# A change to a kernel

A Trainium2 kernel in raw Bass. Each change is traced through the code before it is run; then its result is given, and at the end why.

## The kernel

This version passes the check below.

~~~python
import concourse.bass as bass
from concourse import mybir
from contextlib import ExitStack
BATCH, FIELDS, DIM, CIN = 1024, 39, 16, 128
DENSE, HID1, HID2 = 16, 512, 256
P = 128
PAIR = 2
PAIRS = BATCH // (P * PAIR)
COLS = 512
CHUNK_B = COLS // DIM
TILE_CHUNKS = P // CHUNK_B
CHUNKS = PAIR * TILE_CHUNKS
PAIR_B = PAIR * P
BLOCKS = COLS // P
BLOCK_B = P // DIM
GW = FIELDS + 1
SPLIT = 3
SR = SPLIT * FIELDS
SHIFTS = [(0, 17, 12), (6, 5, 38), (7, 35, 28), (14, 22, 14), (10, 16, 28)]
PRODUCTS = [(0, 1), (0, 2), (1, 2), (0, 3), (1, 3), (1, 4), (2, 4)]
REPS, PRODS = len(SHIFTS), len(PRODUCTS)
KEPT = 3
USED_BY = [sum(s <= r for _, s in PRODUCTS) for r in range(REPS)]
HALVED = [0, 2, 3, 4, 6]
WHOLE = [i for i in range(PRODS) if i not in HALVED]
NH, NW = len(HALVED), len(WHOLE)
NEAR = [(15, 20), (29, 33), (2, 4), (5, 7)]
NEAR_FIELDS = [f for run in NEAR for f in range(*run)]
NEAR_ROWS = 125
TENSOR = {"usual": "C0 C1 R1+1 R2+1 T0-1 C2 C3 G0-1 R3+1 S0 G1-1 C4 R4+1 S1 C5 C6 G2-1 E0 R0+2 G3-1"}
SCALAR = {"usual": "K1+1 K2+1 V0-1 H0+1 G0-1 H2+1 S0 H3+1 G1-1 H4+1 S1 X0 H6+1 G2-1 K0+2 G3-1"}
VECTOR = {"usual": "P0+1 P1+1 P2+1 L0+1 P3+1 L2+1 P4+1 P5+1 L3+1 P6+1 L4+1 S0 L6+1 D0"}
CIN2_STEP = 1
TENSOR["cin2"] = "C0 C1 R1+1 R2+1 T0-1 C2 C3 R3+1 C4 R4+1 S0 G0-1 G1-1 C5 C6 G2-1 E0 R0+2 G3-1"
SCALAR["cin2"] = "K1+1 K2+1 V0-1 H0+1 H2+1 H3+1 H4+1 H6+1 S0 G0-1 G1-1 X0 G2-1 K0+2 G3-1"
LATE_STEP = TILE_CHUNKS - 1
TENSOR["before late"] = TENSOR["usual"].replace("R0+2 ", "")
SCALAR["before late"] = SCALAR["usual"].replace("K0+2 ", "")
VECTOR["before late"] = VECTOR["usual"].replace("S0 D0", "D0 S0")
TENSOR["late"] = "C0 C1 T0-1 C2 G0-1 G1-1 C3 S0 C4 C5 S1 R0+1 R1+1 G2-1 R2+1 E0 C6 G3-1 R3+1 R4+1 R0+2"
SCALAR["late"] = "V0-1 G0-1 G1-1 S0 S1 K0+1 K1+1 G2-1 K2+1 X0 H0+1 G3-1 H2+1 H3+1 H4+1 K0+2 H6+1"
def some(count):
    return not isinstance(count, int) or count > 0
def exists(k):
    return not isinstance(k, int) or 0 <= k < PAIRS * CHUNKS
def operations(orders, p, c):
    k, kind = p * CHUNKS + c, "usual"
    if some(p):
        kind = "cin2" if c == CIN2_STEP else kind
    else:
        kind = {LATE_STEP - 1: "before late", LATE_STEP: "late"}.get(c, kind)
    for word in orders.get(kind, orders["usual"]).split():
        offset = int(word[2:] or 0)
        if word[0] == "S" or exists(k + offset):
            yield word[0], int(word[1]), k + offset, c + offset
def rows(q):
    return bass.ds(q * PAIR_B, PAIR_B)
def shared_use(p, c, s):
    if c == CHUNKS - 2 or c == (2 if some(p) else LATE_STEP):
        tile = p * PAIR + c // TILE_CHUNKS + 1
        if not isinstance(tile, int) or tile < PAIR * PAIRS:
            return "prep", s, tile
    elif some(p):
        kind, blocks = {CIN2_STEP: ("cin2", [0]), 3: ("top1", [0, 1]), 4: ("top1", [2, 3]), 5: ("top2", [0, 1]),
                        7: ("top3", [0])}.get(c, ("none", []))
        if s < len(blocks):
            return kind, blocks[s], p - 1
    return "none", 0, p
TAIL_AT = {"cin2": 0, "top1": 1, "top2": 1 + HID1 // P, "top3": 1 + HID1 // P + HID2 // P}
PREP, TAIL = 2, 1 + HID1 // P + HID2 // P + 1
def build(nc, ids, ids_t, row_numbers, near_per_row, tables, sel, ident, block_mask, w0a, w0b, w1, dense_t, wt1, b1, wt2, b2, wt3, out):
    fp32, fp32r, bf16, i32 = mybir.dt.float32, mybir.dt.float32r, mybir.dt.bfloat16, mybir.dt.int32
    ALU, ACT = mybir.AluOpType, mybir.ActivationFunctionType
    M1, M2 = HID1 // P, HID2 // P
    ctx = ExitStack()
    with ctx:
        def sb(name, shape, dt=fp32):
            return ctx.enter_context(nc.sbuf_tensor(name, shape, dt))
        def pb(name, shape, dt=fp32):
            return ctx.enter_context(nc.psum_tensor(name, shape, dt))
        def sem(name):
            return ctx.enter_context(nc.semaphore(name))
        ids_all = sb("ids_all", [P, PAIR * PAIRS, FIELDS], i32)
        ids_tile = sb("ids_tile", [P, PAIR, FIELDS], i32)
        emb = sb("emb", [P, PAIR, FIELDS, DIM])
        parts = sb("parts", [P, DIM, SPLIT, FIELDS], bf16)
        parts_t = sb("parts_t", [SR, PAIR, P, DIM], bf16)
        kept = sb("kept", [SR, 2, KEPT, COLS])
        prod_hi = sb("prod_hi", [SR, 2, NH, COLS], fp32r)
        prod_lo = sb("prod_lo", [SR, 2, NH, COLS], fp32r)
        prod = sb("prod", [SR, 2, NW, COLS])
        x1 = sb("x1", [P, 2, COLS])
        x1_t = sb("x1_t", [P, 2, BLOCKS, CIN])
        emb_diag = sb("emb_diag", [P, 2, BLOCKS, BLOCK_B, GW])
        gram = sb("gram", [P, GW, PAIR_B])
        z12 = sb("z12", [P, 2, PAIR_B])
        room = gram[:, :, :].rearrange("p m b -> p (m b)")
        staging = room[0:SR, :]
        w0 = staging[:, 0:PRODS * CIN].rearrange("p (i o) -> p i o", o=CIN)
        w0_b = staging[:, PRODS * CIN:2 * PRODS * CIN].rearrange("p (i o) -> p i o", o=CIN)
        sel_f = staging[:, 2 * PRODS * CIN:2 * PRODS * CIN + REPS * SR].rearrange("p (r j) -> p r j", j=SR)
        near_room = room[0:NEAR_ROWS, 2 * PRODS * CIN + REPS * SR:]
        near_max, n_near = max(near_per_row), len(NEAR_FIELDS)
        sizes = [n_near * near_max * DIM, 2 * near_max * P, n_near * P]
        ends = [sum(sizes[:i]) for i in range(4)]
        near = near_room[:, ends[0]:ends[1]].rearrange("p (t j d) -> p t j d", t=n_near, d=DIM)
        one_hot = near_room[:, ends[1]:ends[2]].rearrange("p (a j b) -> p a j b", a=2, b=P)
        near_ids = near_room[:, ends[2]:ends[3]].rearrange("p (t b) -> p t b", b=P)
        near_ids_int = sb("near_ids_int", [NEAR_ROWS, n_near, P], i32)
        row_sb = sb("row_sb", [NEAR_ROWS, n_near, near_max])
        dense_sb = sb("dense_sb", [DENSE, BATCH])
        h1 = sb("h1", [P, M1, PAIR_B])
        h2 = sb("h2", [P, M2, PAIR_B])
        y_sb = sb("y_sb", [1, BATCH])
        sel_b = sb("sel_b", [SR, REPS, SR], bf16)
        id_f = sb("id_f", [P, P])
        id_b = sb("id_b", [P, P], bf16)
        mask = sb("mask", [P, BLOCK_B])
        w0_hi = sb("w0_hi", [SR, NH, CIN], fp32r)
        w0_lo = sb("w0_lo", [SR, NH, CIN], fp32r)
        w0_whole = sb("w0_whole", [SR, NW, CIN])
        w1_sb = sb("w1_sb", [P, FIELDS, CIN])
        wt1_z = sb("wt1_z", [P, 2, HID1])
        wt1_d = sb("wt1_d", [DENSE, HID1])
        b1_sb = sb("b1_sb", [P, M1])
        wt2_sb = sb("wt2_sb", [P, M1, HID2])
        b2_sb = sb("b2_sb", [P, M2])
        wt3_sb = sb("wt3_sb", [P, M2])
        rep_ps = [pb(f"rep_ps{i}", [P, COLS]) for i in range(2)]
        prod_ps = [pb(f"prod_ps{i}", [P, COLS]) for i in range(2)]
        x1_ps = pb("x1_ps", [P, COLS])
        x1_t_ps = pb("x1_t_ps", [P, BLOCKS, CIN])
        gram_ps = pb("gram_ps", [P, COLS])
        misc_ps = pb("misc_ps", [P, COLS])
        emb_t_ps = misc_ps[:, 0:BLOCKS * P].rearrange("p (q r) -> p q r", r=P)
        near_ps = prod_ps[1][:, 0:len(NEAR_FIELDS) * DIM].rearrange("p (t d) -> p t d", d=DIM)
        block_ps = [t[:, 0:BLOCK_B * GW] for t in (gram_ps, x1_t_ps[:, :, :].rearrange("p q o -> p (q o)"))]
        tail_ps = [misc_ps[:, 0:PAIR_B], gram_ps[:, 0:PAIR_B]]
        parts_ps = misc_ps[:, :].bitcast(bf16)\
            .rearrange("p (d b) -> p d b", b=P)
        HALF_D = DIM // PREP
        def is_last(q):
            return isinstance(q, int) and q == PAIRS - 1
        def tail_bank(kind, m, q):
            return tail_ps[(TAIL_AT[kind] + m) % 2 if is_last(q) else 0]
        ids_loaded, sel_loaded, id_loaded, mask_loaded = (sem(n) for n in (
            "ids_loaded", "sel_loaded", "id_loaded", "mask_loaded"))
        w0_loaded, w1_loaded, top_loaded = sem("w0_loaded"), sem("w1_loaded"), sem("top_loaded")
        y_stored = sem("y_stored")
        near_ids_loaded, near_loaded, row_loaded = sem("near_ids_loaded"), sem("near_loaded"), sem("row_loaded")
        near_ids_ready, one_hot_ready = sem("near_ids_ready"), sem("one_hot_ready")
        near_picked, near_copied = sem("near_picked"), sem("near_copied")
        gathered_first = sem("gathered_first")
        ids_copied = sem("ids_copied")
        gathering = sem("gathering")
        gathered = [sem(f"gathered{h}") for h in range(PAIR)]
        sel_ready, w0_ready = sem("sel_ready"), sem("w0_ready")
        diag_ones = sem("diag_ones")
        split_steps = sem("split_steps")
        parts_turned = sem("parts_turned")
        parts_t_ready = sem("parts_t_ready")
        rep_ready = sem("rep_ready")
        rep_copied = sem("rep_copied")
        prod_ready = sem("prod_ready")
        hi_ready, lo_ready = sem("hi_ready"), sem("lo_ready")
        x1_ready, x1_copied = sem("x1_ready"), sem("x1_copied")
        x1_turned, emb_turned = sem("x1_turned"), sem("emb_turned")
        x1_t_copied, diag_ready = sem("x1_t_copied"), sem("diag_ready")
        gram_ready, gram_copied = sem("gram_ready"), sem("gram_copied")
        tail_ready, tail_copied = sem("tail_ready"), sem("tail_copied")
        block = ctx.enter_context(nc.Block())
        @block.sync
        def _(sp):
            sp.dma_start(ids_all[:, :, :], ids.rearrange("(t p) f -> p t f", p=P)).then_inc(ids_loaded, 16)
            t = 0
            for f0, f1 in NEAR:
                sp.dma_start(near_ids_int[:, t:t + f1 - f0, :],
                             ids_t[None, f0:f1, 0:P].broadcast_to([NEAR_ROWS, f1 - f0, P])).then_inc(near_ids_loaded, 16)
                t += f1 - f0
            sp.dma_start(row_sb[:, :, :], row_numbers).then_inc(row_loaded, 16)
            for t, f in enumerate(NEAR_FIELDS):
                sp.dma_start(near[:, t, 0:near_per_row[t], :],
                             tables[f].rearrange("(p j) d -> p j d", p=NEAR_ROWS)).then_inc(near_loaded, 16)
            sp.dma_start(id_f[:, :], ident).then_inc(id_loaded, 16)
            sp.dma_start(sel_f[:, :, :], sel).then_inc(sel_loaded, 16)
            sp.dma_start(w0[:, :, :], w0a).then_inc(w0_loaded, 16)
            sp.dma_start(w0_b[:, :, :], w0b).then_inc(w0_loaded, 16)
            sp.dma_start(mask[:, :], block_mask).then_inc(mask_loaded, 16)
            sp.dma_start(w1_sb[:, :, :], w1.rearrange("(m n) o -> n m o", n=CIN)).then_inc(w1_loaded, 16)
            sp.dma_start(wt1_z[:, :, :],
                         wt1[0:2 * P, :].rearrange("(k p) n -> p k n", p=P)).then_inc(top_loaded, 16)
            sp.dma_start(wt1_d[:, :], wt1[2 * P:2 * P + DENSE, :]).then_inc(top_loaded, 16)
            sp.dma_start(wt2_sb[:, :, :], wt2.rearrange("(k p) n -> p k n", p=P)).then_inc(top_loaded, 16)
            sp.dma_start(b1_sb[:, :], b1).then_inc(top_loaded, 16)
            sp.dma_start(b2_sb[:, :], b2).then_inc(top_loaded, 16)
            sp.dma_start(wt3_sb[:, :], wt3).then_inc(top_loaded, 16)
            sp.dma_start(dense_sb[:, :], dense_t).then_inc(top_loaded, 16)
            sp.wait_ge(tail_copied, TAIL * PAIRS)
            sp.dma_start(out.rearrange("b a -> a b"), y_sb[:, :]).then_inc(y_stored, 16)
            sp.wait_ge(y_stored, 16)
        @block.gpsimd
        def _(pool):
            pool.wait_ge(ids_loaded, 16)
            def gather(p, h, first):
                if not first:
                    pool.wait_ge(split_steps, 4 * (p * PAIR - PAIR + h + 1))
                src = ids_all[:, h, :] if first else ids_all[:, bass.ds(p * PAIR + h, 1), :]\
                    .rearrange("p a f -> p (a f)")
                nc.gpsimd.tensor_copy(ids_tile[:, h, :], src).then_inc(ids_copied, 1)
                pool.wait_ge(ids_copied, p * PAIR + h + 1)
                pool.sem_inc(gathering, 1)
                for f in range(FIELDS):
                    if first and h == 0 and f in NEAR_FIELDS:
                        continue
                    pool.indirect_dma_start(emb[:, h, f, :], None, tables[f],
                                            bass.IndirectOffsetOnAxis(ap=ids_tile[:, h, f:f + 1], axis=0)
                                            ).then_inc(gathered_first if first and h == 0 else gathered[h], 16)
            for h in range(PAIR):
                gather(0, h, True)
            with pool.Fori(1, PAIRS) as p:
                for h in range(PAIR):
                    gather(p, h, False)
        @block.vector
        def _(dve):
            def split(tile, h):
                base = 4 * tile
                if some(tile):
                    dve.wait_ge(gathered[h], 16 * FIELDS // PAIR * (tile + h))
                else:
                    dve.wait_ge(near_copied, len(NEAR))
                    dve.wait_ge(gathered_first, 16 * (FIELDS - len(NEAR_FIELDS)))
                if some(tile):
                    dve.wait_ge(parts_turned, PREP * tile)
                e = emb[:, h, :, :].rearrange("p f d -> p d f")
                nc.vector.tensor_copy(parts[:, :, 0, :], e).then_inc(split_steps, 1)
                dve.wait_ge(split_steps, base + 1)
                nc.vector.tensor_tensor(e, e, parts[:, :, 0, :], ALU.subtract).then_inc(split_steps, 1)
                dve.wait_ge(split_steps, base + 2)
                nc.vector.tensor_copy(parts[:, :, 1, :], e).then_inc(split_steps, 1)
                dve.wait_ge(split_steps, base + 3)
                nc.vector.tensor_tensor(parts[:, :, 2, :], e, parts[:, :, 1, :], ALU.subtract
                                        ).then_inc(split_steps, 1)
            def multiply(k, c, i):
                a, r = PRODUCTS[i]
                if i == 0 or PRODUCTS[i - 1][1] != r:
                    dve.wait_ge(rep_ready, k * REPS + r + 1)
                    dve.wait_ge(rep_copied, k * KEPT + min(r + 1, KEPT))
                if i in HALVED:
                    n = HALVED.index(i)
                    if some(k * NH + n - 1):
                        dve.wait_ge(lo_ready, k * NH + n - 1)
                    dst = prod_ps[(c * NH + n) % 2][0:SR, :]
                else:
                    n = WHOLE.index(i)
                    if n == 0 and some(k - 1):
                        dve.wait_ge(x1_ready, k - 1)
                    dst = prod[:, c % 2, n, :]
                nc.vector.tensor_tensor(dst, kept[:, c % 2, a, :], rep_ps[(c * REPS + r) % 2][0:SR, :],
                                        ALU.mult).then_inc(prod_ready, 1)
            def low_part(k, c, i):
                n = HALVED.index(i)
                dve.wait_ge(hi_ready, k * NH + n + 1)
                nc.vector.tensor_tensor(prod_lo[:, c % 2, n, :], prod_ps[(c * NH + n) % 2][0:SR, :],
                                        prod_hi[:, c % 2, n, :].bitcast(fp32), ALU.subtract).then_inc(lo_ready, 1)
            def diagonal(k, c):
                dve.wait_ge(emb_turned, k + 1)
                if some(k - 1):
                    dve.wait_ge(gram_ready, (k - 1) * BLOCKS)
                e = emb_t_ps[:, :, None, 0:FIELDS].broadcast_to([P, BLOCKS, BLOCK_B, FIELDS])
                m = mask[:, None, :, None].broadcast_to([P, BLOCKS, BLOCK_B, FIELDS])
                nc.vector.tensor_tensor(emb_diag[:, c % 2, :, :, 0:FIELDS], e, m, ALU.mult).then_inc(diag_ready, 1)
            def step(p, c):
                for what, i, k_of, c_of in operations(VECTOR, p, c):
                    if what == "P":
                        multiply(k_of, c_of, i)
                    elif what == "L":
                        low_part(k_of, c_of, i)
                    elif what == "D":
                        diagonal(k_of, c_of)
                    elif shared_use(p, c + 1, 0)[0] == "prep":
                        split(shared_use(p, c + 1, 0)[2], ((c + 1) // TILE_CHUNKS + 1) % PAIR)
            dve.wait_ge(near_ids_loaded, 16 * len(NEAR))
            nc.vector.tensor_copy(near_ids, near_ids_int[:, :, :]).then_inc(near_ids_ready, 1)
            dve.wait_ge(near_ids_ready, 1)
            dve.wait_ge(row_loaded, 16)
            for t, n in enumerate(near_per_row):
                if t >= 2:
                    dve.wait_ge(near_picked, t - 1)
                nc.vector.tensor_tensor(one_hot[:, t % 2, 0:n, :],
                                        near_ids[:, t, None, :].broadcast_to([NEAR_ROWS, n, P]),
                                        row_sb[:, t, 0:n, None].broadcast_to([NEAR_ROWS, n, P]),
                                        ALU.is_equal).then_inc(one_hot_ready, 1)
            dve.wait_ge(mask_loaded, 16)
            for c in range(2):
                nc.vector.tensor_copy(emb_diag[:, c, :, :, FIELDS],
                                      mask[:, None, :].broadcast_to([P, BLOCKS, BLOCK_B])).then_inc(diag_ones, 1)
            dve.wait_ge(w0_loaded, 32)
            nc.vector.tensor_tensor(w0[:, :, :], w0[:, :, :], w0_b[:, :, :], ALU.add).then_inc(w0_ready, 1)
            dve.wait_ge(w0_ready, 1)
            for n, i in enumerate(HALVED):
                nc.vector.tensor_copy(w0_hi[:, n, :], w0[:, i, :]).then_inc(w0_ready, 1)
            for n, i in enumerate(WHOLE):
                nc.vector.tensor_copy(w0_whole[:, n, :], w0[:, i, :]).then_inc(w0_ready, 1)
            dve.wait_ge(w0_ready, 1 + PRODS)
            for n, i in enumerate(HALVED):
                nc.vector.tensor_tensor(w0_lo[:, n, :], w0[:, i, :], w0_hi[:, n, :].bitcast(fp32),
                                        ALU.subtract).then_inc(w0_ready, 1)
            split(0, 0)
            for c in range(-2, CHUNKS):
                step(0, c)
            with dve.Fori(1, PAIRS - 1) as p:
                for c in range(CHUNKS):
                    step(p, c)
            for c in range(CHUNKS):
                step(PAIRS - 1, c)
        @block.scalar
        def _(act):
            def copy_rep(k, c, r):
                act.wait_ge(rep_ready, k * REPS + r + 1)
                if r == 0 and some(k - 1):
                    act.wait_ge(prod_ready, (k - 1) * PRODS)
                    act.wait_ge(emb_turned, k - 1)
                nc.scalar.copy(kept[:, c % 2, r, :], rep_ps[(c * REPS + r) % 2][0:SR, :]).then_inc(rep_copied, 1)
            def high_part(k, c, i):
                n = HALVED.index(i)
                act.wait_ge(prod_ready, k * PRODS + i + 1)
                if n == 0 and some(k - 1):
                    act.wait_ge(x1_ready, k - 1)
                nc.scalar.copy(prod_hi[:, c % 2, n, :], prod_ps[(c * NH + n) % 2][0:SR, :]).then_inc(hi_ready, 1)
            def copy_x1(k, c):
                act.wait_ge(x1_ready, k + 1)
                if some(k - 1):
                    act.wait_ge(x1_turned, k - 1)
                nc.scalar.copy(x1[:, c % 2, :], x1_ps[:, :]).then_inc(x1_copied, 1)
            def copy_x1_t(k, c):
                act.wait_ge(x1_turned, k + 1)
                if some(k - 1):
                    act.wait_ge(gram_ready, (k - 1) * BLOCKS)
                nc.scalar.copy(x1_t[:, c % 2, :, :], x1_t_ps[:, :, :]).then_inc(x1_t_copied, 1)
            def copy_gram(k, c, q):
                act.wait_ge(gram_ready, k * BLOCKS + q + 1)
                b0 = (c % CHUNKS) * CHUNK_B + q * BLOCK_B
                nc.scalar.copy(gram[:, :, b0:b0 + BLOCK_B],
                               block_ps[q % 2].rearrange("p (b m) -> p m b", m=GW)).then_inc(gram_copied, 1)
            def prep(tile, h, g):
                act.wait_ge(parts_turned, tile * PREP + g + 1)
                nc.scalar.copy(parts_t[:, h, :, g * HALF_D:(g + 1) * HALF_D],
                               parts_ps[0:SR, :, :].rearrange("p d b -> p b d")).then_inc(parts_t_ready, 1)
            def cin2(q):
                act.wait_ge(tail_ready, q * TAIL + 1)
                nc.scalar.copy(z12[:, 0, :], gram[:, FIELDS, :])
                nc.scalar.copy(z12[:, 1, :], tail_bank("cin2", 0, q)).then_inc(tail_copied, 1)
                act.wait_ge(tail_copied, q * TAIL + 1)
            def relu(q, dst, bias, kind, m):
                act.wait_ge(tail_ready, q * TAIL + TAIL_AT[kind] + m + 1)
                nc.scalar.activation(dst[:, m, :], tail_bank(kind, m, q), ACT.Relu,
                                     bias=bias[:, m:m + 1]).then_inc(tail_copied, 1)
            def result(q):
                act.wait_ge(tail_ready, (q + 1) * TAIL)
                nc.scalar.copy(y_sb[0:1, rows(q)], tail_bank("top3", 0, q)[0:1, :]).then_inc(tail_copied, 1)
            def from_shared(kind, m, q, h):
                if kind == "prep":
                    prep(q, h, m)
                elif kind == "cin2":
                    cin2(q)
                elif kind == "top1":
                    relu(q, h1, b1_sb, kind, m)
                elif kind == "top2":
                    relu(q, h2, b2_sb, kind, m)
                elif kind == "top3":
                    result(q)
            def step(p, c):
                for what, i, k_of, c_of in operations(SCALAR, p, c):
                    if what == "K":
                        copy_rep(k_of, c_of, i)
                    elif what == "H":
                        high_part(k_of, c_of, i)
                    elif what == "X":
                        copy_x1(k_of, c_of)
                    elif what == "V":
                        copy_x1_t(k_of, c_of)
                    elif what == "G":
                        copy_gram(k_of, c_of, i)
                    elif what == "S":
                        from_shared(*shared_use(p, c, i), (c // TILE_CHUNKS + 1) % PAIR)
            act.wait_ge(sel_loaded, 16)
            nc.scalar.copy(sel_b[:, :, :], sel_f[:, :, :]).then_inc(sel_ready, 1)
            act.wait_ge(id_loaded, 16)
            nc.scalar.activation(id_b[:, :], id_f[:, :], ACT.Relu).then_inc(sel_ready, 1)
            act.wait_ge(top_loaded, 7 * 16)
            act.wait_ge(near_picked, len(NEAR_FIELDS))
            t = 0
            for f0, f1 in NEAR:
                nc.scalar.copy(emb[:, 0, f0:f1, :], near_ps[:, t:t + f1 - f0, :]).then_inc(near_copied, 1)
                t += f1 - f0
            for g in range(PREP):
                prep(0, 0, g)
            for c in range(-2, CHUNKS):
                step(0, c)
            with act.Fori(1, PAIRS - 1) as p:
                for c in range(CHUNKS):
                    step(p, c)
            for c in range(CHUNKS + 1):
                step(PAIRS - 1, c)
            cin2(PAIRS - 1)
            for m in range(M1):
                relu(PAIRS - 1, h1, b1_sb, "top1", m)
            for m in range(M2):
                relu(PAIRS - 1, h2, b2_sb, "top2", m)
            result(PAIRS - 1)
        @block.tensor
        def _(pe):
            def replicate(k, c, r):
                if r >= 2:
                    pe.wait_ge(rep_copied, k * KEPT + r - 1)
                    if r > 2:
                        pe.wait_ge(prod_ready, k * PRODS + USED_BY[r - 2])
                elif some(k):
                    pe.wait_ge(prod_ready, (k - 1) * PRODS + USED_BY[r + 3])
                b0 = (c % TILE_CHUNKS) * CHUNK_B
                rhs = parts_t[:, (c // TILE_CHUNKS) % PAIR, b0:b0 + CHUNK_B, :].rearrange("p b d -> p (b d)")
                nc.tensor.matmul(rep_ps[(c * REPS + r) % 2][0:SR, :], sel_b[:, r, :], rhs,
                                 start=True, stop=True).then_inc(rep_ready, 1)
            def cin1(k, c, i):
                if i == 0 and some(k):
                    pe.wait_ge(x1_copied, k)
                start, stop = i == 0, i == PRODS - 1
                if i in WHOLE:
                    n = WHOLE.index(i)
                    pe.wait_ge(prod_ready, k * PRODS + i + 1)
                    mm = nc.tensor.matmul(x1_ps[:, :], w0_whole[:, n, :], prod[:, c % 2, n, :], start=start, stop=stop)
                else:
                    n = HALVED.index(i)
                    pe.wait_ge(lo_ready, k * NH + n + 1)
                    hi, lo = prod_hi[:, c % 2, n, :], prod_lo[:, c % 2, n, :]
                    nc.tensor.matmul(x1_ps[:, :], w0_hi[:, n, :], hi, start=start, stop=False)
                    nc.tensor.matmul(x1_ps[:, :], w0_hi[:, n, :], lo, start=False, stop=False)
                    mm = nc.tensor.matmul(x1_ps[:, :], w0_lo[:, n, :], hi, start=False, stop=stop)
                if i == PRODS - 1:
                    mm.then_inc(x1_ready, 1)
            def turn_x1(k, c):
                pe.wait_ge(x1_copied, k + 1)
                if some(k):
                    pe.wait_ge(gram_copied, k * BLOCKS)
                for q in range(BLOCKS):
                    mm = nc.tensor.transpose(x1_t_ps[:, q, :], x1[:, c % 2, q * P:(q + 1) * P], id_f[:, :])
                mm.then_inc(x1_turned, 1)
            def turn_emb(k, c):
                pe.wait_ge(rep_copied, k * KEPT + 1)
                if some(k):
                    pe.wait_ge(diag_ready, k)
                for q in range(BLOCKS):
                    mm = nc.tensor.transpose(emb_t_ps[:, q, 0:SR], kept[:, c % 2, 0, q * P:(q + 1) * P],
                                             id_f[0:SR, 0:SR])
                mm.then_inc(emb_turned, 1)
            def gram_block(k, c, q):
                if q == 0:
                    pe.wait_ge(x1_t_copied, k + 1)
                    pe.wait_ge(diag_ready, k + 1)
                if q != 1 and some(k * BLOCKS + q - 1):
                    pe.wait_ge(gram_copied, k * BLOCKS + q - 1)
                nc.tensor.matmul(block_ps[q % 2], x1_t[:, c % 2, q, :],
                                 emb_diag[:, c % 2, q, :, :].rearrange("p b m -> p (b m)"),
                                 start=True, stop=True).then_inc(gram_ready, 1)
            def prep(tile, h, g):
                if g == 0:
                    pe.wait_ge(split_steps, 4 * (tile + 1))
                else:
                    pe.wait_ge(parts_t_ready, tile * PREP + g)
                for d in range(HALF_D):
                    mm = nc.tensor.transpose(parts_ps[0:SR, d, :],
                                             parts[:, g * HALF_D + d, :, :].rearrange("p s f -> p (s f)"), id_b[:, :])
                mm.then_inc(parts_turned, 1)
            def cin2(q):
                pe.wait_ge(gram_copied, (q + 1) * (CHUNKS * BLOCKS))
                for m in range(FIELDS):
                    mm = nc.tensor.matmul(tail_bank("cin2", 0, q), w1_sb[:, m, :], gram[:, m, :],
                                          start=(m == 0), stop=(m == FIELDS - 1))
                mm.then_inc(tail_ready, 1)
            def tail_start(q, kind, m):
                at = TAIL_AT[kind] + m
                pe.wait_ge(tail_copied, q * TAIL + (at - 1 if is_last(q) and at > 1 else at))
                return tail_bank(kind, m, q)
            def tail_input(q, kind, j):
                if is_last(q):
                    pe.wait_ge(tail_copied, q * TAIL + TAIL_AT[kind] + j + 1)
            def top1(q, m):
                o, cols = tail_start(q, "top1", m), slice(m * P, (m + 1) * P)
                nc.tensor.matmul(o, wt1_z[:, 0, cols], z12[:, 0, :], start=True, stop=False)
                nc.tensor.matmul(o, wt1_z[:, 1, cols], z12[:, 1, :], start=False, stop=False)
                nc.tensor.matmul(o, wt1_d[:, cols], dense_sb[:, rows(q)], start=False, stop=True).then_inc(tail_ready, 1)
            def top2(q, m):
                o = tail_start(q, "top2", m)
                for j in range(M1):
                    tail_input(q, "top1", j)
                    mm = nc.tensor.matmul(o, wt2_sb[:, j, m * P:(m + 1) * P], h1[:, j, :],
                                          start=(j == 0), stop=(j == M1 - 1))
                mm.then_inc(tail_ready, 1)
            def top3(q):
                o = tail_start(q, "top3", 0)
                for j in range(M2):
                    tail_input(q, "top2", j)
                    mm = nc.tensor.matmul(o[0:1, :], wt3_sb[:, j:j + 1], h2[:, j, :],
                                          start=(j == 0), stop=(j == M2 - 1))
                mm.then_inc(tail_ready, 1)
            def to_shared(kind, m, q, h):
                if kind == "prep":
                    prep(q, h, m)
                elif kind == "cin2":
                    cin2(q)
                elif kind == "top1":
                    top1(q, m)
                elif kind == "top2":
                    top2(q, m)
                elif kind == "top3":
                    top3(q)
            def wait_copied(kind, m, q, h):
                if kind == "prep":
                    pe.wait_ge(parts_t_ready, q * PREP + m + 1)
                elif kind != "none":
                    pe.wait_ge(tail_copied, q * TAIL + TAIL_AT[kind] + m + 1)
            def step(p, c):
                k, h = p * CHUNKS + c, (c // TILE_CHUNKS + 1) % PAIR
                for what, i, k_of, c_of in operations(TENSOR, p, c):
                    if what == "R":
                        if i == 0 and c_of % TILE_CHUNKS == 0:
                            pe.wait_ge(parts_t_ready, (p * PAIR + c_of // TILE_CHUNKS + 1) * PREP)
                        replicate(k_of, c_of, i)
                    elif what == "C":
                        cin1(k_of, c_of, i)
                    elif what == "T":
                        turn_x1(k_of, c_of)
                    elif what == "E":
                        for s in (0, 1):
                            wait_copied(*shared_use(p, c, s), h)
                        turn_emb(k_of, c_of)
                    elif what == "G":
                        gram_block(k_of, c_of, i)
                    elif what == "S" and shared_use(p, c, i)[0] != "none":
                        if i == 0:
                            pe.wait_ge(diag_ready, k)
                        to_shared(*shared_use(p, c, i), h)
            pe.wait_ge(near_loaded, 16 * len(NEAR_FIELDS))
            for t, n in enumerate(near_per_row):
                pe.wait_ge(one_hot_ready, t + 1)
                for j in range(n):
                    mm = nc.tensor.matmul(near_ps[:, t, :], one_hot[:, t % 2, j, :], near[:, t, j, :],
                                          start=(j == 0), stop=(j == n - 1))
                mm.then_inc(near_picked, 1)
            pe.wait_ge(sel_ready, 2)
            for g in range(PREP):
                prep(0, 0, g)
            pe.wait_ge(w0_ready, 1 + PRODS + NH)
            pe.wait_ge(diag_ones, 2)
            pe.wait_ge(w1_loaded, 16)
            pe.wait_ge(top_loaded, 7 * 16)
            for c in range(-2, CHUNKS):
                step(0, c)
            with pe.Fori(1, PAIRS - 1) as p:
                for c in range(CHUNKS):
                    step(p, c)
            for c in range(CHUNKS + 1):
                step(PAIRS - 1, c)
            cin2(PAIRS - 1)
            for m in range(M1):
                top1(PAIRS - 1, m)
            for m in range(M2):
                top2(PAIRS - 1, m)
            top3(PAIRS - 1)
def product_layout(np):
    none = FIELDS * FIELDS
    ab = np.full((SR, PRODS), none)
    ba = np.full((SR, PRODS), none)
    seen = set()
    for i, (r, s) in enumerate(PRODUCTS):
        for j in range(3):
            for m in range(FIELDS):
                a, b = (m + SHIFTS[r][j]) % FIELDS, (m + SHIFTS[s][j]) % FIELDS
                if (min(a, b), max(a, b)) in seen:
                    continue
                seen.add((min(a, b), max(a, b)))
                ab[j * FIELDS + m, i] = a * FIELDS + b
                if a != b:
                    ba[j * FIELDS + m, i] = b * FIELDS + a
    assert len(seen) == FIELDS * (FIELDS + 1) // 2
    return ab, ba
def kernel(**inputs):
    import numpy as np
    import concourse.bacc as bacc
    from concourse.bass_utils import run_bass_kernel_spmd
    nc = bacc.Bacc("TRN2", target_bir_lowering=False, num_devices=1)
    sel = np.zeros((SR, REPS, SR), np.float32)
    for r, shifts in enumerate(SHIFTS):
        for j in range(3):
            for m in range(FIELDS):
                for part in range(SPLIT):
                    sel[part * FIELDS + (m + shifts[j]) % FIELDS, r, j * FIELDS + m] = 1.0
    ident = np.eye(P, dtype=np.float32)
    block_mask = np.zeros((P, BLOCK_B), np.float32)
    for b in range(BLOCK_B):
        block_mask[b * DIM:(b + 1) * DIM, b] = 1.0
    w0 = np.concatenate([inputs["L0_rec_W0"], np.zeros((1, CIN), np.float32)])
    ab, ba = product_layout(np)
    near_per_row = [inputs[f"tbl_{f}"].shape[0] // NEAR_ROWS for f in NEAR_FIELDS]
    row_numbers = np.full((NEAR_ROWS, len(NEAR_FIELDS), max(near_per_row)), -1, np.float32)
    for t, n in enumerate(near_per_row):
        row_numbers[:, t, 0:n] = np.arange(NEAR_ROWS * n).reshape(NEAR_ROWS, n)
    arrays = {
        "ids": np.ascontiguousarray(inputs["ids"]), "ids_t": np.ascontiguousarray(inputs["ids"].T),
        "row_numbers": row_numbers,
        **{f"tbl_{f}": np.ascontiguousarray(inputs[f"tbl_{f}"]) for f in range(FIELDS)},
        "sel": sel, "ident": ident, "block_mask": block_mask,
        "w0a": w0[ab], "w0b": w0[ba],
        "w1": np.ascontiguousarray(inputs["L0_rec_W1"]),
        "dense_t": np.ascontiguousarray(inputs["dense_ctx"].T),
        "wt1": np.ascontiguousarray(inputs["W_top1"]),
        "b1": np.ascontiguousarray(inputs["b_top1"].reshape(-1, P).T),
        "wt2": np.ascontiguousarray(inputs["W_top2"]),
        "b2": np.ascontiguousarray(inputs["b_top2"].reshape(-1, P).T),
        "wt3": np.ascontiguousarray(inputs["W_top3"].reshape(-1, P).T),
    }
    ap = {n: nc.dram_tensor(n, a.shape, mybir.dt.from_np(a.dtype), kind="ExternalInput").ap()
          for n, a in arrays.items()}
    out = nc.dram_tensor("y", (BATCH, 1), mybir.dt.float32, kind="ExternalOutput").ap()
    build(nc, ap["ids"], ap["ids_t"], ap["row_numbers"], near_per_row, [ap[f"tbl_{f}"] for f in range(FIELDS)], ap["sel"], ap["ident"], ap["block_mask"],
          ap["w0a"], ap["w0b"], ap["w1"], ap["dense_t"], ap["wt1"], ap["b1"], ap["wt2"], ap["b2"], ap["wt3"], out)
    return run_bass_kernel_spmd(nc, [arrays], core_ids=[0]).results[0]["y"]
~~~

## The check

Each version is built for the chip and then run in the instruction-level simulator with its race detector on. The run must end, and the outputs must be finite and agree with the reference within bounds. A version can fail by a data race, a semaphore race, a deadlock, NaN or inf, wrong values, a read of memory that it has not written, or a refusal by the build. The simulator fills memory that was never written with NaN and refuses most reads of bytes that still belong to an earlier tile. The race detector takes semaphore waits and drains, with what follows from them, as order. Queue order serves between TensorE's matmuls and transposes, except in the row-tile case below; on another engine it does not order a compute instruction's write after an earlier compute instruction's read, whatever the distance. It also counts as data races, when nothing orders them, two engines on one PSUM bank and 32-partition quadrant, reads included; two matmuls from different row tiles of one tiling mode into one bank and quadrant; and two Pool instructions in which different Q7 cores both read or both write the same 16 partitions, the cores being counted from each operand's start partition. A wait on an engine's compute instruction covers its earlier compute instructions. Most reads of SBUF or PSUM bytes last written under another tensor's name are refused, padding included.

## Change 1, to the kernel above

~~~diff
--- before.py
+++ after.py
@@ -24,9 +24,13 @@
 HALVED = [0, 2, 3, 4, 6]
 WHOLE = [i for i in range(PRODS) if i not in HALVED]
 NH, NW = len(HALVED), len(WHOLE)
-NEAR = [(15, 20), (29, 33), (2, 4), (5, 7)]
+NEAR = [(15, 20), (2, 4), (29, 33), (5, 7)]
 NEAR_FIELDS = [f for run in NEAR for f in range(*run)]
+NEAR_RUNS = [(f0, f1, sum(b - a for a, b in NEAR[:r])) for r, (f0, f1) in enumerate(NEAR)]
+NEAR_HALF = 7
+assert all(t + f1 - f0 <= NEAR_HALF or t >= NEAR_HALF for f0, f1, t in NEAR_RUNS)
 NEAR_ROWS = 125
+ONE_HOTS = 6
 TENSOR = {"usual": "C0 C1 R1+1 R2+1 T0-1 C2 C3 G0-1 R3+1 S0 G1-1 C4 R4+1 S1 C5 C6 G2-1 E0 R0+2 G3-1"}
 SCALAR = {"usual": "K1+1 K2+1 V0-1 H0+1 G0-1 H2+1 S0 H3+1 G1-1 H4+1 S1 X0 H6+1 G2-1 K0+2 G3-1"}
 VECTOR = {"usual": "P0+1 P1+1 P2+1 L0+1 P3+1 L2+1 P4+1 P5+1 L3+1 P6+1 L4+1 S0 L6+1 D0"}
@@ -101,17 +105,18 @@
         sel_f = staging[:, 2 * PRODS * CIN:2 * PRODS * CIN + REPS * SR].rearrange("p (r j) -> p r j", j=SR)
         near_room = room[0:NEAR_ROWS, 2 * PRODS * CIN + REPS * SR:]
         near_max, n_near = max(near_per_row), len(NEAR_FIELDS)
-        sizes = [n_near * near_max * DIM, 2 * near_max * P, n_near * P]
+        sizes = [n_near * near_max * DIM, ONE_HOTS * near_max * P // 2, n_near * P]
         ends = [sum(sizes[:i]) for i in range(4)]
         near = near_room[:, ends[0]:ends[1]].rearrange("p (t j d) -> p t j d", t=n_near, d=DIM)
-        one_hot = near_room[:, ends[1]:ends[2]].rearrange("p (a j b) -> p a j b", a=2, b=P)
+        one_hot = near_room[:, ends[1]:ends[2]].bitcast(bf16).rearrange("p (a j b) -> p a j b", a=ONE_HOTS, b=P)
         near_ids = near_room[:, ends[2]:ends[3]].rearrange("p (t b) -> p t b", b=P)
+        near_parts = sb("near_parts", [NEAR_ROWS, n_near, near_max, SPLIT, DIM], bf16)
         near_ids_int = sb("near_ids_int", [NEAR_ROWS, n_near, P], i32)
         row_sb = sb("row_sb", [NEAR_ROWS, n_near, near_max])
         dense_sb = sb("dense_sb", [DENSE, BATCH])
         h1 = sb("h1", [P, M1, PAIR_B])
         h2 = sb("h2", [P, M2, PAIR_B])
-        y_sb = sb("y_sb", [1, BATCH])
+        y_sb = dense_sb[0:1, :]
         sel_b = sb("sel_b", [SR, REPS, SR], bf16)
         id_f = sb("id_f", [P, P])
         id_b = sb("id_b", [P, P], bf16)
@@ -133,7 +138,10 @@
         gram_ps = pb("gram_ps", [P, COLS])
         misc_ps = pb("misc_ps", [P, COLS])
         emb_t_ps = misc_ps[:, 0:BLOCKS * P].rearrange("p (q r) -> p q r", r=P)
-        near_ps = prod_ps[1][:, 0:len(NEAR_FIELDS) * DIM].rearrange("p (t d) -> p t d", d=DIM)
+        near_ps = [prod_ps[a][:, 0:NEAR_HALF * SPLIT * DIM].rearrange("p (t s d) -> p t s d", s=SPLIT, d=DIM)
+                   for a in range(2)]
+        def near_run(f0, f1, t, part):
+            return near_ps[t // NEAR_HALF][:, t % NEAR_HALF:t % NEAR_HALF + f1 - f0, part, :]
         block_ps = [t[:, 0:BLOCK_B * GW] for t in (gram_ps, x1_t_ps[:, :, :].rearrange("p q o -> p (q o)"))]
         tail_ps = [misc_ps[:, 0:PAIR_B], gram_ps[:, 0:PAIR_B]]
         parts_ps = misc_ps[:, :].bitcast(bf16)\
@@ -149,7 +157,10 @@
         y_stored = sem("y_stored")
         near_ids_loaded, near_loaded, row_loaded = sem("near_ids_loaded"), sem("near_loaded"), sem("row_loaded")
         near_ids_ready, one_hot_ready = sem("near_ids_ready"), sem("one_hot_ready")
-        near_picked, near_copied = sem("near_picked"), sem("near_copied")
+        near_filled = sem("near_filled")
+        near_split = sem("near_split")
+        near_picked = sem("near_picked")
+        near_first, near_added = sem("near_first"), sem("near_added")
         gathered_first = sem("gathered_first")
         ids_copied = sem("ids_copied")
         gathering = sem("gathering")
@@ -172,11 +183,9 @@
         @block.sync
         def _(sp):
             sp.dma_start(ids_all[:, :, :], ids.rearrange("(t p) f -> p t f", p=P)).then_inc(ids_loaded, 16)
-            t = 0
-            for f0, f1 in NEAR:
+            for f0, f1, t in NEAR_RUNS:
                 sp.dma_start(near_ids_int[:, t:t + f1 - f0, :],
                              ids_t[None, f0:f1, 0:P].broadcast_to([NEAR_ROWS, f1 - f0, P])).then_inc(near_ids_loaded, 16)
-                t += f1 - f0
             sp.dma_start(row_sb[:, :, :], row_numbers).then_inc(row_loaded, 16)
             for t, f in enumerate(NEAR_FIELDS):
                 sp.dma_start(near[:, t, 0:near_per_row[t], :],
@@ -196,7 +205,7 @@
             sp.dma_start(wt3_sb[:, :], wt3).then_inc(top_loaded, 16)
             sp.dma_start(dense_sb[:, :], dense_t).then_inc(top_loaded, 16)
             sp.wait_ge(tail_copied, TAIL * PAIRS)
-            sp.dma_start(out.rearrange("b a -> a b"), y_sb[:, :]).then_inc(y_stored, 16)
+            sp.dma_start(out.rearrange("b a -> a b"), y_sb).then_inc(y_stored, 16)
             sp.wait_ge(y_stored, 16)
         @block.gpsimd
         def _(pool):
@@ -227,7 +236,7 @@
                 if some(tile):
                     dve.wait_ge(gathered[h], 16 * FIELDS // PAIR * (tile + h))
                 else:
-                    dve.wait_ge(near_copied, len(NEAR))
+                    dve.wait_ge(near_added, 2 * len(NEAR))
                     dve.wait_ge(gathered_first, 16 * (FIELDS - len(NEAR_FIELDS)))
                 if some(tile):
                     dve.wait_ge(parts_turned, PREP * tile)
@@ -279,14 +288,24 @@
                         diagonal(k_of, c_of)
                     elif shared_use(p, c + 1, 0)[0] == "prep":
                         split(shared_use(p, c + 1, 0)[2], ((c + 1) // TILE_CHUNKS + 1) % PAIR)
+            for t, n in enumerate(near_per_row):
+                if n < near_max:
+                    nc.vector.memset(near[:, t, n:, :], 0.0).then_inc(near_filled, 1)
             dve.wait_ge(near_ids_loaded, 16 * len(NEAR))
             nc.vector.tensor_copy(near_ids, near_ids_int[:, :, :]).then_inc(near_ids_ready, 1)
             dve.wait_ge(near_ids_ready, 1)
             dve.wait_ge(row_loaded, 16)
             for t, n in enumerate(near_per_row):
-                if t >= 2:
-                    dve.wait_ge(near_picked, t - 1)
-                nc.vector.tensor_tensor(one_hot[:, t % 2, 0:n, :],
+                if t >= ONE_HOTS:
+                    dve.wait_ge(near_picked, t - ONE_HOTS + 1)
+                if t == ONE_HOTS - 3:
+                    dve.wait_ge(near_split, 1)
+                    nc.vector.tensor_tensor(near, near, near_parts[:, :, :, 0, :], ALU.subtract).then_inc(near_split, 1)
+                if t == ONE_HOTS - 1:
+                    dve.wait_ge(near_split, 3)
+                    nc.vector.tensor_tensor(near_parts[:, :, :, 2, :], near, near_parts[:, :, :, 1, :],
+                                            ALU.subtract).then_inc(near_split, 1)
+                nc.vector.tensor_tensor(one_hot[:, t % ONE_HOTS, 0:n, :],
                                         near_ids[:, t, None, :].broadcast_to([NEAR_ROWS, n, P]),
                                         row_sb[:, t, 0:n, None].broadcast_to([NEAR_ROWS, n, P]),
                                         ALU.is_equal).then_inc(one_hot_ready, 1)
@@ -305,6 +324,13 @@
             for n, i in enumerate(HALVED):
                 nc.vector.tensor_tensor(w0_lo[:, n, :], w0[:, i, :], w0_hi[:, n, :].bitcast(fp32),
                                         ALU.subtract).then_inc(w0_ready, 1)
+            dve.wait_ge(near_first, len(NEAR))
+            for part in (1, 2):
+                for r, (f0, f1, t) in enumerate(NEAR_RUNS):
+                    if part == 2:
+                        dve.wait_ge(near_added, r + 1)
+                    e = emb[:, 0, f0:f1, :]
+                    nc.vector.tensor_tensor(e, near_run(f0, f1, t, part), e, ALU.add).then_inc(near_added, 1)
             split(0, 0)
             for c in range(-2, CHUNKS):
                 step(0, c)
@@ -357,7 +383,7 @@
                                      bias=bias[:, m:m + 1]).then_inc(tail_copied, 1)
             def result(q):
                 act.wait_ge(tail_ready, (q + 1) * TAIL)
-                nc.scalar.copy(y_sb[0:1, rows(q)], tail_bank("top3", 0, q)[0:1, :]).then_inc(tail_copied, 1)
+                nc.scalar.copy(y_sb[:, rows(q)], tail_bank("top3", 0, q)[0:1, :]).then_inc(tail_copied, 1)
             def from_shared(kind, m, q, h):
                 if kind == "prep":
                     prep(q, h, m)
@@ -383,16 +409,19 @@
                         copy_gram(k_of, c_of, i)
                     elif what == "S":
                         from_shared(*shared_use(p, c, i), (c // TILE_CHUNKS + 1) % PAIR)
+            act.wait_ge(near_loaded, 16 * n_near)
+            act.wait_ge(near_filled, sum(n < near_max for n in near_per_row))
+            nc.scalar.copy(near_parts[:, :, :, 0, :], near).then_inc(near_split, 1)
+            act.wait_ge(near_split, 2)
+            nc.scalar.copy(near_parts[:, :, :, 1, :], near).then_inc(near_split, 1)
             act.wait_ge(sel_loaded, 16)
             nc.scalar.copy(sel_b[:, :, :], sel_f[:, :, :]).then_inc(sel_ready, 1)
             act.wait_ge(id_loaded, 16)
             nc.scalar.activation(id_b[:, :], id_f[:, :], ACT.Relu).then_inc(sel_ready, 1)
             act.wait_ge(top_loaded, 7 * 16)
-            act.wait_ge(near_picked, len(NEAR_FIELDS))
-            t = 0
-            for f0, f1 in NEAR:
-                nc.scalar.copy(emb[:, 0, f0:f1, :], near_ps[:, t:t + f1 - f0, :]).then_inc(near_copied, 1)
-                t += f1 - f0
+            act.wait_ge(near_picked, n_near)
+            for f0, f1, t in NEAR_RUNS:
+                nc.scalar.copy(emb[:, 0, f0:f1, :], near_run(f0, f1, t, 0)).then_inc(near_first, 1)
             for g in range(PREP):
                 prep(0, 0, g)
             for c in range(-2, CHUNKS):
@@ -540,12 +569,12 @@
                         if i == 0:
                             pe.wait_ge(diag_ready, k)
                         to_shared(*shared_use(p, c, i), h)
-            pe.wait_ge(near_loaded, 16 * len(NEAR_FIELDS))
+            pe.wait_ge(near_split, 4)
             for t, n in enumerate(near_per_row):
                 pe.wait_ge(one_hot_ready, t + 1)
                 for j in range(n):
-                    mm = nc.tensor.matmul(near_ps[:, t, :], one_hot[:, t % 2, j, :], near[:, t, j, :],
-                                          start=(j == 0), stop=(j == n - 1))
+                    mm = nc.tensor.matmul(near_ps[t // NEAR_HALF][:, t % NEAR_HALF, :, :], one_hot[:, t % ONE_HOTS, j, :],
+                                          near_parts[:, t, j, :, :], start=(j == 0), stop=(j == n - 1))
                 mm.then_inc(near_picked, 1)
             pe.wait_ge(sel_ready, 2)
             for g in range(PREP):
~~~

### Trace

**Step 1, hunks in order.**
- Constants: `NEAR` is reordered; `NEAR_RUNS`, `NEAR_HALF = 7` and `ONE_HOTS = 6` are added.
- Views: `one_hot` becomes six bf16 slots inside `gram`; `near_parts` is new SBUF; `y_sb` becomes `dense_sb[0:1, :]`.
- PSUM: `near_ps` becomes two views, on `prod_ps[0]` and `prod_ps[1]`.
- Semaphores: `near_copied` goes; `near_filled`, `near_split`, `near_first` and `near_added` come.
- Sync: the run loop uses `NEAR_RUNS`; the last DMA reads the new `y_sb`.
- Vector: memsets of the `near` tails, two subtractions among the one-hots, and additions into `emb`. `split(0, 0)` waits on `near_added`.
- Scalar: two copies into `near_parts`; the `emb` copies take part 0; `result` writes into `dense_sb`.
- Tensor: waits `near_split` 4, then bf16 matmuls with 48 output columns.

**Step 2, run indices.** The runs are (15,20) at t=0, (2,4) at t=5, (29,33) at t=7, (5,7) at t=11, so `n_near` is 13. Run 1 ends at 7, runs 2 and 3 start at or after 7, so the assertion holds. `near_run` for run 2 takes view 1, rows 0:4, and for run 3 rows 4:6. The PE writes t=7..12 into view 1, rows 0..5. They agree. `near_per_row`, `row_numbers` and the DMAs all follow the same `NEAR_FIELDS` order.

**Step 3, room inside `gram`.** The row has 40·256 = 10240 words. `near_room` starts at 1792 + 585 = 2377, leaving 7863. The views need 208m + 384m + 1664 for m = `near_max`, so m must be at most 10. The table sizes are not printed; the old sizes allowed up to 13. At m=10 the need is 7584, which fits.

**Step 4, SBUF total, in bytes per partition.**
- `ids_all` 1248, `ids_tile` 312, `emb` 4992, `parts` 3744, `parts_t` 8192, `kept` 12288: 30776.
- `prod_hi` and `prod_lo` 40960, `prod` 8192, `x1` 4096, `x1_t` 4096, `emb_diag` 10240, `gram` 40960, `z12` 2048: running 141368.
- `near_ids_int` 6656, `dense_sb` 4096, `h1` 4096, `h2` 2048: 158264.
- `sel_b` 1170, `id_f` 512, `id_b` 256, `mask` 32, the three `w0_*` 6144: 166378.
- `w1_sb` 19968, `wt1_z` 4096, `wt1_d` 2048, `wt2_sb` 4096, biases and `wt3_sb` 32: 196618.
- `row_sb` 52m and `near_parts` 13·m·3·16·2 = 1248m: 13000 at m=10, giving 209618.

The Trainium skill's SBUF page puts usable space near 208 KiB, so about 3200 remain at m=10, before small padding. With the old `y_sb` it would have been 213714, over. This fits for every m that step 3 allows.

**Step 5, the `near_split` chain.** Can different increments meet one wait? ACT waits `near_loaded` 208 and the full `near_filled` count, copies part 0, and makes the value 1. DVE at t=3 waits 1, subtracts in place, and makes it 2. ACT waits 2, copies part 1, and makes it 3. DVE at t=5 waits 3, writes part 2, and makes it 4. The PE waits 4. Each increment follows a wait for its predecessor, so the order is total. The in-place subtraction follows ACT's read of `near`, the DMA and the memsets through this chain. The memset covers rows `n:` while the DMA covers `0:n`: disjoint, together the whole tile, so the wide copies read no unwritten byte.

**Step 6, possible deadlock.** Does DVE need the PE before t=5? At t=0..5 no `near_picked` wait is issued, as `t >= ONE_HOTS` is false. ACT needs only DMAs and memsets issued ahead of the loop. At t=6 DVE waits `near_picked` 1; the PE by then has `near_split` 4 and `one_hot_ready` 1. At t=12 it waits 7. No cycle. ACT reaches `near_picked` 13 only after its own copies.

**Step 7, one-hot slots.** Slot t%6 was last read for t−6, and `near_picked` t−5 counts exactly t−5 finished groups, indices 0..t−6. Only `0:n` is written and only j<n is read. 0 and 1 are exact in bf16. The bitcast slice doubles 384m words to 768m elements, equal to 6·m·128.

**Step 8, matmuls and PSUM.** Output per group is 3·16 = 48 columns, seven groups 336 fp32 = 1344 bytes, inside a 2 KiB bank. Stationary [125,128] and moving [125,3,16] are both bf16. A later group's `start` clears bits in the bank but not data, and earlier groups there are finished, so nothing more accumulates on them. ACT reads after `near_picked` 13; DVE reads after `near_first` 4, so no two engines share a bank then.

**Step 9, additions into `emb`.** For part 1 DVE reads `emb` written by ACT, ordered by `near_first`. For part 2, run r waits `near_added` r+1, the part-1 add of the same run; only DVE increments it, in order. Each instruction has one PSUM and one SBUF input. The total is 8, which `split(0, 0)` awaits, so its in-place work on `emb` is ordered. Do DVE's later writes to `prod_ps` race with these reads? Queue order would not serve, but that same wait covers all eight. Hi, middle and lo restore the fp32 value within rounding.

**Step 10, `gram` reused.** `copy_gram` overwrites `near` and `one_hot`. ACT's own earlier reads of `near` end before increment 3, which leads through DVE and PE to `near_picked` 13, awaited by ACT. DVE's reads of `near_ids` lead through `one_hot_ready` to the same wait; its part-2 read of `near` leads through `near_split` 4.

**Step 11, `y_sb` in `dense_sb`.** `result(q)` writes row 0 at `rows(q)`. `top1(q)` read those columns before `tail_ready` (q+1)·14, which `result` awaits; a later `top1` reads other columns. The dense DMA is covered by ACT's `top_loaded` wait. The final DMA waits `tail_copied` 56, by when all 1024 columns are results.

**Step 12, weighing.** No fault was found. The riskiest new access is `result` writing over `dense_sb`, closed by `act.wait_ge(tail_ready, (q + 1) * TAIL)`. What remains is the unprinted `near_max`, which beyond 10 would make the build fail. The forecast is a pass.

Verdict before the run: it passes the check (chance of passing: 88 in 100).

### Result

The version passed the check.

## Why change 1 passed

A near version deadlocked:

~~~text
DeadlockException: Deadlock detected!
simulate(): machine quiescent with 17 timeline(s) still parked — deadlock:
  core 0 I-1737: parked on SemWait { wait: SyncWait { sync_type: semaphore, id: 115, ant_name: Some("near_picked"), wait_mode: sem_ge_imm, wait_value: Some(13), wait_reg: None }, receive_overhead_ns: 8 }
  core 0 I-2921: parked on SemWait { wait: SyncWait { sync_type: semaphore, id: 114, ant_name: Some("near_split"), wait_mode: sem_ge_imm, wait_value: Some(4), wait_reg: None }, receive_overhead_ns: 12 }
[cut]
~~~

From that version to this one:

~~~diff
--- before.py
+++ after.py
@@ -299,8 +299,8 @@
                 if t >= ONE_HOTS:
                     dve.wait_ge(near_picked, t - ONE_HOTS + 1)
-                if t == ONE_HOTS - 1:
+                if t == ONE_HOTS - 3:
                     dve.wait_ge(near_split, 1)
                     nc.vector.tensor_tensor(near, near, near_parts[:, :, :, 0, :], ALU.subtract).then_inc(near_split, 1)
-                if t == ONE_HOTS:
+                if t == ONE_HOTS - 1:
                     dve.wait_ge(near_split, 3)
                     nc.vector.tensor_tensor(near_parts[:, :, :, 2, :], near, near_parts[:, :, :, 1, :],
~~~

The new Vector loop could most easily break where it serves the PE while waiting for it. The PE starts no near matmul before `pe.wait_ge(near_split, 4)`, and the fourth increment is the DVE's write of part 2. From t=6 on the DVE issues `dve.wait_ge(near_picked, t - ONE_HOTS + 1)`, which only the PE can meet.

`if t == ONE_HOTS - 1:` keeps it right: part 2 is issued at t=5, before the first `near_picked` wait. At t=5 the DVE needs only `near_split` 3, which ACT supplies after the DVE's subtraction at t=3.

The near version had `if t == ONE_HOTS:`. There, at t=6, the DVE meets `near_picked` 1 ahead of part 2, so `near_split` stops at 3. The message shows I-2921 parked on `near_split` 4, which fits the PE, and I-1737 on `near_picked` 13, which fits ACT's wait before the `emb` copies. The DVE's own wait is cut; by the code it is `near_picked` 1, since ACT, parked on `near_picked` 13, has already raised `near_split` to 3. The rule comes from the code: a wait must not precede, on its queue, an increment that its own signal needs. Moving the first subtraction from t=5 to t=3 was not needed to break this cycle (not run separately).

On a chip. No chip run of this version is shown, and a pass in the simulator leaves that open.

The trace in hindsight. Step 6 decided it: "At t=0..5 no `near_picked` wait is issued", with part 2 at t=5, is the exact line the near version crossed.

Step 11 has two false numbers: "`tail_ready` (q+1)·14" and "`tail_copied` 56". `TAIL` is 1 + 4 + 2 + 1 = 8, so the waits are (q+1)·8 and 32; its ordering argument stands. Step 6 is also false where it says "ACT needs only DMAs and memsets issued ahead of the loop": ACT also waits `near_split` 2, which the DVE's subtraction at t=3, inside the loop, supplies. That closes no cycle, since the subtraction waits only on `near_split` 1. The sums of steps 3 and 4 recount correctly.

Steps 3 and 4 rested on the unprinted `near_max`; the pass settles that the layout fits, hence at most 10. Step 12 ranked `result` over `dense_sb` as riskiest, while the nearby failure lay in step 6's order. That ranking missed the narrowest margin, though step 6 had closed it.

To carry over. When producer work is slotted into a loop whose later trips wait on the consumer, check that the last increment the consumer needs for its first result is issued before the first trip that waits on that consumer.
